# A change to a kernel

A Trainium2 kernel in raw Bass. Each change is traced through the code before it is run; then its result is given, and at the end why.

## The inputs

The reference program's inputs, by name, type and shape:

~~~text
x: float32 [4, 128, 512]
ctx_512: float32 [4, 2048, 256]
L0_xattn_Wq: float32 [512, 512]
L0_xattn_bq: float32 [512]
L0_xattn_Wk: float32 [256, 512]
L0_xattn_bk: float32 [512]
L0_xattn_Wv: float32 [256, 512]
L0_xattn_bv: float32 [512]
L0_attn_D: float32 [512]
L0_attn_Lambda_re: float32 [64]
L0_attn_Lambda_im: float32 [64]
L0_attn_log_dt: float32 [512]
L0_attn_W_re: float32 [512, 64]
L0_attn_W_im: float32 [512, 64]
L0_ffn_w_gate: float32 [512, 8]
L0_ffn_b_gate: float32 [8]
L0_ffn_W1: float32 [8, 512, 2048]
L0_ffn_b1: float32 [8, 2048]
L0_ffn_W2: float32 [8, 2048, 512]
L0_ffn_b2: float32 [8, 512]
~~~

## The kernel

This version passes the check below. Parts that the changes do not touch are left out, as marked.

~~~python
from contextlib import ExitStack
import concourse.bass as bass
from concourse import mybir
F32 = mybir.dt.float32
F32R = mybir.dt.float32r
I32 = mybir.dt.int32
U32 = mybir.dt.uint32
ALU = mybir.AluOpType
ACT = mybir.ActivationFunctionType
AX = mybir.AxisListType.X
P = 128
NB, LQ, D = 4, 128, 512
LK, DC = 2048, 256
NS = 64
NE, DM = 8, 2048
DCH, CCH, MCH = D // P, DC // P, DM // P
KCH = LK // P
NQ = 4
KPQ = KCH // NQ
AH, BL = 16, 8
HG = P // AH
CT = 4
TW = P // CT
MAXW = NE + (NB * LQ - NE) // TW
META = MAXW + 2
RING = 10
HALVES = [(p, h) for p in (0, 2, 1, 3, 4, 5, 7, 6, 8, 9, 10) for h in range(2)]
NSLOT = len(HALVES) + 1
UNITS = 8
HN = 1024 // CT
HC = HN // P
EPS = 1e-5
NO_TOKEN = 1024
ROUND = 1.5 * 2.0 ** 23
TWO_PI = 6.283185307179586
TABLES = {}
_at = 0
for _name, _n in (("ident", P), ("ones", P), ("cos_f", P), ("sin_f", P), ("cos_t", P), ("sin_t", P),
                  ("pick", P + BL - 1), ("own", HG), ("token", NB), ("earlier", P), ("iota", P), ("blocks", NB), ("rank_e", NE),
                  ("before_e", (NE + 1) * NE)):
    TABLES[_name] = (_at, _at + _n)
    _at += _n
TABLE_COLS = _at
COLS = 149
K1 = 16
WK = DC + 4
S_BANK = [0, 1, 2, 3]
T0, T1, T2, O_BANK = 4, 5, 6, 7
H_BANK, Y_BANK, PART_BANK = (1, 2), 0, (7, 5, 6)
SUMS = CT - 1
FILLS = [(S_BANK[d], ("wqk", d)) for d in range(DCH)]
FILLS += [((T0, T1, T2, O_BANK)[b], ("xnT", b)) for b in range(NB)] + [(S_BANK[3], ("bias",))]
FILLS += [(S_BANK[c], ("q", c)) for c in range(CCH)] + [(O_BANK, ("qb", 0))]
FILLS += [(S_BANK[j], ("s", 0, j)) for j in range(NQ)] + [(T0, ("qb", 1))]
for _b in range(NB - 1):
    for _j in range(NQ):
        FILLS += [((T1, T2)[_j % 2], ("pT", _b, _j)), (S_BANK[_j], ("s", _b + 1, _j))]
    FILLS.append((O_BANK, ("pv", _b)))
    if _b:
        FILLS += [(T0, ("anT", _b - 1)), (T0, ("av", _b - 1))]
FILLS += [(T1, ("pT", 3, 0)), (T2, ("pT", 3, 1)), (T0, ("anT", 2)), (T1, ("pT", 3, 2)), (O_BANK, ("pv", 3)),
          (T2, ("pT", 3, 3)), (T0, ("av", 2)), (T0, ("anT", 3)), (T0, ("av", 3))]
FILLS += [((*S_BANK, T1, T2)[_f % 6], ("k1", _f)) for _f in range(K1)]
FILLS += [(T1, ("uc", 0)), (T2, ("us", 0)), (T0, ("k2",)), (S_BANK[2], ("uc", 1)), (S_BANK[3], ("us", 1)),
          (S_BANK[0], ("k3", 0)), (S_BANK[1], ("k3", 1)), (O_BANK, ("uc", 2)), (T0, ("us", 2)), (S_BANK[0], ("y", 0)),
          (T1, ("uc", 3)), (T2, ("us", 3)), (S_BANK[1], ("y", 1)), (S_BANK[2], ("x2T", 0)), (S_BANK[3], ("y", 2)),
          (S_BANK[2], ("lg", 0)), (O_BANK, ("x2T", 1)), (T0, ("y", 3)), (O_BANK, ("lg", 1)), (T1, ("x2T", 2)),
          (T1, ("lg", 2)), (T2, ("x2T", 3)), (T2, ("lg", 3)), (S_BANK[0], ("route",)), (T0, ("hotT",)),
          *(((T1, T2, O_BANK, T0)[b], ("b2", b)) for b in range(NB))]
FILLS += [(S_BANK[c], ("xs", c)) for c in range(DCH)] + [(O_BANK, ("meta",))]
FILL_NO = {}
FILL_COUNT = [0] * 8
for _bank, _what in FILLS:
    FILL_COUNT[_bank] += 1
    FILL_NO[_what] = (_bank, FILL_COUNT[_bank])
def perceiver_layer(nc, x, ctx, ctx_turned, wq_t, wkb_t, bkq, wv, bv, log_dt, w_ri, lam, d_skip,
                    w_gate, b_gate, w1, b1, w2, b2, times, tables, out):
    sends_ahead = nc.dram_tensor("sends_ahead", (3, NB), F32, kind="Internal").ap()
    with ExitStack() as stack:
        def sb(name, shape, dt=F32):
            return stack.enter_context(nc.sbuf_tensor(name, shape, dt))
        def sem(name):
            return stack.enter_context(nc.semaphore(name))
        bank = stack.enter_context(nc.psum_tensor("bank", [P, 8, 512], F32))
        def next_at():
            return -(-nc.sbuf_base // 32) * 32
        ring_at = next_at()
        ring = sb("ring", [P, RING, 4096])
        x_ext = sb("x_ext", [P, NB, D + 2])
        x_sb = x_ext[:, :, 0:D]
        work_at = next_at()
        work = sb("work", [P, 4096])
# ... lines 93 to 104 left out
        def table(name):
            lo, hi = TABLES[name]
            return tab[:, lo:hi]
# ... lines 108 to 128 left out
        def by_heads(v):
            return v.rearrange("p a h -> p (a h)").rearrange("p (g n) -> p g n", n=4 * HG)
        a_mags = [by_heads(v) for v in (u_sb, b_tab[:, 0:4, :], b_tab[:, 4:8, :], b_tab[:, 0:4, :])]
        def heads(v):
            return v.rearrange("p (g h) -> p g h", h=HG)
        def steps_of(first, last):
            return slice(HG * first, HG * last)
        wk_at = 4 * D - DCH * WK
        wk_sb = late[:, wk_at:4 * D].rearrange("p (e c) -> p e c", e=DCH)
        spectra = [[half[:, i * D:(i + 1) * D] for i in range(4)] for half in (work[:, 2048:4096], probs)]
        xn2_t = wri[:, 1, :].rearrange("p (c n) -> p c n", c=DCH)
        wv_sb = hbuf[:].rearrange("p (c n) -> p c n", c=CCH)
# ... lines 141 to 144 left out
        xw = small[:, NE * MCH:NE * MCH + DCH * TW].rearrange("p (c n) -> p c n", c=DCH)
        y_pair = nc.alloc_sbuf_tensor_at("y_pair", [P, 4608], F32, offset=hbuf_at)
        y_out = [y_pair[0:TW, 512 + 3584 * i:1024 + 3584 * i] for i in range(2)]
        y_sum = tab[0:TW, P:P + D]
        meta_prob = small[:, 256:256 + META]
        meta_token = small[0:TW, 256 + META:256 + 2 * META].bitcast(U32)
        b2_sb, hot_t = wri[:, 0, :], kfreq[:, 0, 0:P]
        h_t = [hbuf[:, i * HN:(i + 1) * HN] for i in range(2)]
# ... lines 153 to 161 left out
        def col(n):
            _next[0] += n
            assert _next[0] <= COLS
            return cols[:, _next[0] - n:_next[0]]
        lam_c, decay, times_c = col(2), col(1), col(AH + BL + 3)
        step_l, phase_c = times_c[:, 0:AH + BL], times_c[:, AH + BL:]
        step_mag, step_ph = col(AH + BL), step_l
        bn6, mv = col(6), col(2 * NB)
        rstd, var_eps, m_half = col(NB), col(NB), col(NB)
# ... lines 171 to 177 left out
        spare = row_stats
        out_token = lam_c[0:TW, :].bitcast(U32)
        prob_now = col(1)
        logits = tab[:, TABLES["pick"][0]:TABLES["pick"][0] + NB * NE].rearrange("p (b e) -> p b e", e=NE)
        rt0 = TABLES["cos_f"][0]
        def route(i, n):
            return tab[:, rt0 + i:rt0 + i + n]
# ... lines 185 to 206 left out
        def spread(at, n):
            return hbuf[:, at:at + NB * n].rearrange("p (b n) -> p b n", b=NB)
# ... lines 209 to 215 left out
        d_sb = kfreq[0:1, 1, :]
        filled = [sem(f"bank{k}_filled") for k in range(8)]
        drained = [sem(f"bank{k}_drained") for k in range(8)]
        place_loaded = [sem(f"place{k}_loaded") for k in range(NSLOT)]
        ctx_loaded = [sem(f"ctx{k}_loaded") for k in range(4)]
# ... lines 221 to 229 left out
        dve_step = sem("dve_step")
# ... lines 231 to 248 left out
        xw_ready = sem("xw_ready")
        stages_done = sem("stages_done")
        h_turned = [sem(f"h{s}_turned") for s in range(2)]
        h_biased = [sem(f"h{s}_biased") for s in range(2)]
        h_relu = [sem(f"h{s}_relu") for s in range(2)]
        prob_set = sem("prob_set")
        y_part_ready, y_summed = sem("y_part_ready"), sem("y_summed")
        send_turn, rows_sent = sem("send_turn"), [sem(f"rows{i}_sent") for i in range(2)]
        rows_written, prob_ready = sem("rows_written"), sem("prob_ready")
        def weight_room(j):
            if j % NSLOT == len(HALVES):
                return x_ext[:].rearrange("p b n -> p (b n)")[:, 0:2048]
            p, h = HALVES[j % NSLOT]
            place = ring[:, p, :] if p < RING else work[:]
            return place[:, h * 2048:(h + 1) * 2048]
        def weight_loaded(eng, j):
            eng.wait_ge(place_loaded[j % NSLOT], 16 * (j // NSLOT + 1))
        def after_fill(eng, what):
            b, n = FILL_NO[what]
            eng.wait_ge(filled[b], n)
        def after_read(eng, what):
            b, n = FILL_NO[what]
            eng.wait_ge(drained[b], n)
        def may_fill(eng, what):
            b, n = FILL_NO[what]
            if n > 1:
                eng.wait_ge(drained[b], n - 1)
            return bank[:, b, :]
        def did_fill(ins, what):
            ins.then_inc(filled[FILL_NO[what][0]], 1)
        def may_read(eng, what):
            after_fill(eng, what)
            return bank[:, FILL_NO[what][0], :]
        def did_read(ins, what):
            ins.then_inc(drained[FILL_NO[what][0]], 1)
        def sorted_tokens(eng, c, copy):
            src = may_read(eng, ("xs", c))
            did_read(copy(xs_t[:, c, 0:NB * P], src), ("xs", c))
        def window_row(offset, i):
            return nc.s_assert_within(offset + i * TW, 0, NB * P,
                                      skip_runtime_bounds_check_because="windows cover only the tokens there are")
        def first_layer(e, s, k):
            return weight_room(UNITS * e + 2 * s + k).rearrange("p (d m) -> p d m", d=2)
        def second_layer(e, s, c):
            return weight_room(UNITS * e + 4 + 2 * s + c).rearrange("p (j n) -> p j n", j=CT)
        block = stack.enter_context(nc.Block())
        @block.sync
        def _(sp):
            sp.dma_start(dt_sb, log_dt.partition_broadcast(P)).then_inc(params_loaded, 16)
            sp.dma_start(wk_sb, wkb_t).then_inc(qk_loaded, 16)
            def load_wq(d):
                sp.dma_start(wq_sb[:, d, :, :], wq_t[d]).then_inc(wq_loaded[d], 16)
            def load_x(b):
                sp.dma_start(x_sb[:, b, :], x[b * P:(b + 1) * P, :]).then_inc(x_loaded[b], 16)
# ... lines 303 to 311 left out
            def load_turned(b):
                sp.dma_start(ctx_t[b], ctx_turned[b].rearrange("(c p) n -> p c n", p=P)) \
                    .then_inc(ctx_loaded[2 * (b % 2)], 16)
            def load_context(b):
                sp.dma_start(ring[:, 2 * (b % 2) + 1, :], ctx[b].rearrange("(p k) c -> p (k c)", p=P)) \
                    .then_inc(ctx_loaded[2 * (b % 2) + 1], 16)
# ... lines 318 to 333 left out
            def load_unit(j):
                e, u = divmod(j, UNITS)
                src = w1[e, u] if u < 4 else w2[e, u - 4]
                dst = weight_room(j)
                sp.dma_start(dst, src).then_inc(place_loaded[j % NSLOT], 16)
# ... lines 339 to 357 left out
            last = [sp.value_load(win_i[0:1, e + 1:e + 2], min_val=0, max_val=MAXW) for e in range(NE)]
            for j in range(NSLOT, NE * UNITS):
                e, u = divmod(j - NSLOT, UNITS)
                sp.wait_ge(stages_done, UNITS * last[e] + u + 1)
                weight_loaded(sp, j - NSLOT)
                load_unit(j)
        @block.scalar
        def _(act):
            act.dma_start(lam_c, lam).then_inc(params_loaded, 16)
            act.dma_start(times_c, times).then_inc(params_loaded, 16)
            act.dma_start(bkq_sb, bkq.rearrange("(e p) k -> p e k", p=P)).then_inc(bkq_loaded, 16)
            act.dma_start(wg_sb[:], w_gate.rearrange("(c p) e -> p c e", p=P)).then_inc(gate_loaded, 16)
            act.dma_start(bg_sb[:], b_gate.partition_broadcast(P)).then_inc(gate_loaded, 16)
            act.wait_ge(params_loaded, 48)
            act.activation(decay, lam_c[:, 0:1], ACT.Exp).then_inc(dt_ready, 1)
            act.activation(dt_sb, dt_sb, ACT.Exp).then_inc(dt_ready, 1)
            act.wait_ge(dt_ready, 2)
            act.wait_ge(step_ph_ready, 1)
            def turns(first, last):
                for i in range(first, last):
                    if i < AH:
                        dst, shift = a_tab[:, :, steps_of(i, i + 1)], phase_c[:, 0:1]
                    else:
                        dst, shift = heads(b_sin1[:, i - AH, :]), phase_c[:, 1:2]
                    ins = act.activation(dst, heads(dt_sb), ACT.Identity, scale=step_ph[:, i:i + 1], bias=shift)
                    if i % 2:
                        ins.then_inc(turns_ready, 1)
            def a_sines(i):
                act.wait_ge(a_phase_ready, 2 * i + 2)
                sines = a_tab[:, :, steps_of(max(4 * i, 1), 4 * i + 4)]
                act.activation(sines, sines, ACT.Sin, scale=-TWO_PI).then_inc(a_sin_ready, 1)
            def b_sines(i):
                act.wait_ge(b_turned_ready, 2 * i + 2)
                sines = b_sin1[:, max(4 * i, 1):4 * i + 4, :]
                act.activation(sines, sines, ACT.Sin, scale=-TWO_PI).then_inc(b_sin_ready, 1)
                act.wait_ge(half_ready, 2)
                sines = b_sin2[:, max(4 * i, 1):4 * i + 4, :]
                act.activation(sines, sines, ACT.Sin, scale=-TWO_PI, bias=quarter).then_inc(b_sin_ready, 1)
            def weights_copy(d):
                src = may_read(act, ("wqk", d))
                act.activation(wqk[:, d, :], src[:, 0:DC], ACT.Identity)
                did_read(act.activation(wqb[:, d:d + 1], src[:, DC:DC + 1], ACT.Identity), ("wqk", d))
            def turned_rows(b):
                src = may_read(act, ("xnT", b))
                did_read(act.activation(xn1_t[:, :, b * P:(b + 1) * P], src.rearrange("p (c n) -> p c n", c=DCH),
                                        ACT.Identity), ("xnT", b))
            turns(1, AH)
            for d in range(DCH):
                weights_copy(d)
            turned_rows(1)
            turned_rows(3)
            src = may_read(act, ("bias",))
            did_read(act.activation(qbias, src[:, 0:3], ACT.Identity), ("bias",))
            a_sines(0)
            after_read(act, ("bias",))
            src = may_read(act, ("q", 0))
            did_read(act.activation(q_t[:, 0, :], src, ACT.Identity, bias=qbias[:, 0:1]), ("q", 0))
            turns(AH + 1, AH + BL // 2)
            a_sines(1)
            a_sines(2)
            turns(AH + BL // 2, AH + BL)
            a_sines(3)
            def softmax_exp(b, j):
                if j == 0:
                    act.wait_ge(rmax_ready, b + 1)
                if b > 0:
                    after_fill(act, ("pT", b - 1, j))
                src = may_read(act, ("s", b, j))
                did_read(act.activation(probs[:, j * 512:(j + 1) * 512], src, ACT.Exp,
                                        bias=nbias[:, b:b + 1], accum_out=rsum[:, NQ * b + j:NQ * b + j + 1]),
                         ("s", b, j))
            def turned_gate_rows(b):
                src = may_read(act, ("x2T", b))
                if b > 0:
                    after_fill(act, ("lg", b - 1))
                did_read(act.activation(xn2_t, src.rearrange("p (c n) -> p c n", c=DCH), ACT.Identity), ("x2T", b))
            def a_magnitudes(first, last):
                act.wait_ge(step_mag_ready, 1)
                for step in range(first, last):
                    i = step // 4
                    if step == 12:
                        act.wait_ge(a_mags_used, 2)
                    k = step % 4
                    ins = act.activation(a_mags[i][:, :, steps_of(k, k + 1)], heads(dt_sb), ACT.Exp,
                                         scale=step_mag[:, step:step + 1])
                    if step % 4 == 3:
                        ins.then_inc(a_mags_ready, 1)
            def b_magnitudes(first, last):
                act.wait_ge(a_mags_used, 3 if first >= 4 else 4)
                for k in range(first, last):
                    if k == 0:
                        act.wait_ge(wri_loaded, 16)
                        act.activation(b_tab[0:NS, 0, :], wri[0:NS, 0, :], ACT.Identity)
                        ins = act.activation(b_tab[NS:P, 0, :], wri[NS:P, 1, :], ACT.Identity, scale=-1.0)
                    else:
                        ins = act.activation(b_tab[:, k, :], dt_sb, ACT.Exp, scale=step_mag[:, AH + k:AH + k + 1])
                    if k % 4 == 3:
                        ins.then_inc(b_mags_ready, 1)
            def turned_probs(b, j):
                src = may_read(act, ("pT", b, j))
                if b > 0:
                    after_fill(act, ("pv", b - 1))
                did_read(act.activation(probs_t[:, KPQ * j:KPQ * j + KPQ, :],
                                        src.rearrange("p (k n) -> p k n", k=KPQ), ACT.Identity),
                         ("pT", b, j))
            softmax_exp(0, 0)
# ... lines 464 to 506 left out
            act.wait_ge(b_phase_ready, BL // 2)
            act.activation(pick_r[:], table("pick"), ACT.Identity).then_inc(pick_ready, 1)
            after_fill(act, ("pv", 3))
            for q in range(K1 // 2):
                for f in (2 * q, 2 * q + 1):
                    after_read(act, ("k1", f))
                n = D * 2 // K1
                act.activation(k_hi[:, :, n * q:n * (q + 1)], k_parts[:, :, n * q:n * (q + 1)], ACT.Identity) \
                    .then_inc(k_hi_ready, 1)
            src = may_read(act, ("k3", 1))
            did_read(act.activation(kfreq[:, 1, :], src, ACT.Identity), ("k3", 1))
            def rows_high(b):
                act.wait_ge(xn2_ready, b + 1)
                act.activation(xn2_hi[b], xn2[:, b, :], ACT.Identity).then_inc(xn2_hi_ready, 1)
            for b in range(NB):
                turned_gate_rows(b)
                rows_high(b)
            after_fill(act, ("k3", 1))
            act.dma_start(b1_sb, b1).then_inc(bias_loaded, 16)
            act.wait_ge(lsub_ready, 1)
            act.activation(lexp, lsub, ACT.Exp).then_inc(lexp_ready, 1)
            src = may_read(act, ("hotT",))
            did_read(act.activation(hot_t, src[:, 0:P], ACT.Identity), ("hotT",))
            act.wait_ge(windows_ready, 2)
            bounds = [act.value_load(win_i[0:1, e:e + 1], min_val=0, max_val=MAXW) for e in range(2)]
            offset = act.value_load(off_i[0:1, 0:1], min_val=0, max_val=NB * P)
            for c in range(0, DCH, 2):
                sorted_tokens(act, c, lambda dst, src: act.activation(dst, src, ACT.Identity))
            def output_moved(w, k):
                act.wait_ge(stages_done, UNITS * w + UNITS)
                act.wait_ge(prob_set, w + 1)
                act.wait_ge(y_summed, SUMS * w + (SUMS if k == 1 else k))
                act.wait_ge(drained[PART_BANK[k - 1]], FILL_COUNT[PART_BANK[k - 1]])
                rows = slice(k * TW, (k + 1) * TW)
                act.activation(y_sum if k == 1 else bank[0:TW, PART_BANK[k - 1], :], bank[rows, Y_BANK, :], ACT.Identity, scale=prob_now[rows]) \
                    .then_inc(y_part_ready, 1)
            def hidden_relu(e, w, s):
                for c in range(HC):
                    act.wait_ge(h_biased[s], HC * w + c + 1)
                    here = h_t[s][:, c * P:(c + 1) * P]
                    act.activation(here, here, ACT.Relu).then_inc(h_relu[s], 1)
            act.wait_ge(bias_loaded, 16)
            for c in range(DCH):
                after_read(act, ("xs", c))
            act.wait_ge(pad_ready, 1)
            for e in range(NE):
                if e > 0:
                    bounds.append(act.value_load(win_i[0:1, e + 1:e + 2], min_val=0, max_val=MAXW))
                    offset = act.value_load(off_i[0:1, e:e + 1], min_val=0, max_val=NB * P)
                with act.If(bounds[e] < bounds[e + 1]):
                    with act.Fori(bounds[e], bounds[e + 1]) as w:
                        first_row = window_row(offset, w - bounds[e])
                        act.wait_ge(stages_done, UNITS * w + 4)
                        act.activation(xw, xs_t[:, :, bass.ds(first_row, TW)], ACT.Identity).then_inc(xw_ready, 1)
                        output_moved(w, 1)
                        output_moved(w, 2)
                        output_moved(w, 3)
                        hidden_relu(e, w, 0)
                        hidden_relu(e, w, 1)
            for k in range(1, CT):
                output_moved(bounds[NE], k)
        @block.vector
        def _(dve):
            steps = [0]
            def link(ins):
                steps[0] += 1
                ins.then_inc(dve_step, 1)
                dve.wait_ge(dve_step, steps[0])
            dve.memset(m_half, -0.5).then_inc(half_ready, 1)
            dve.memset(quarter, TWO_PI / 4).then_inc(half_ready, 1)
            dve.wait_ge(dt_ready, 2)
            dve.tensor_scalar(step_mag, step_l, decay, -1.0, ALU.mult, ALU.mult).then_inc(step_mag_ready, 1)
            dve.tensor_scalar(step_ph, step_l, lam_c[:, 1:2], 1.0 / TWO_PI, ALU.mult, ALU.mult) \
                .then_inc(step_ph_ready, 1)
            def phases(turns, whole, n, ready):
                dve.wait_ge(turns_ready, n)
                if n > 1:
                    dve.wait_ge(*((a_phase_ready, n - 1) if n <= AH // 2 + 1 else (b_phase_ready, n - AH // 2 - 1)))
                link(dve.tensor_scalar(whole, turns, ROUND, ROUND, ALU.add, ALU.subtract))
                dve.tensor_tensor(turns, whole, turns, ALU.subtract).then_inc(ready, 1)
            def a_phases(i):
                first, last = max(2 * i, 1), 2 * i + 2
                phases(a_tab[:, :, steps_of(first, last)], by_group[:, :, steps_of(0, last - first)], i + 1, a_phase_ready)
            def b_phases(i):
                first, last = max(2 * i, 1), 2 * i + 2
                phases(b_sin1[:, first:last, :], round_v[:, 0:last - first, :], AH // 2 + i + 1, b_phase_ready)
            def b_turned(i):
                dve.wait_ge(b_phase_ready, i + 1)
                here = b_sin1[:, max(2 * i, 1):2 * i + 2, :]
                dve.scalar_tensor_tensor(out=b_sin2[:, max(2 * i, 1):2 * i + 2, :], in0=here, scalar=-0.25, in1=here,
                                         op0=ALU.is_lt, op1=ALU.add).then_inc(b_turned_ready, 1)
            norms = [0]
            def norm_stats(tiles):
                first = max(norms[0] - 1, 0) % NB
                norms[0] += 1
                for i, t in enumerate(tiles, first):
                    if norms[0] == 1:
                        dve.wait_ge(x_loaded[t], 16)
                    link(dve.bn_stats(bn6, x_sb[:, t, :]))
                    link(dve.bn_aggr(mv[:, 2 * i:2 * i + 2], bn6))
                var = mv.rearrange("p (t k) -> p t k", k=2)[:, first:first + len(tiles), 1:2]
                dve.tensor_scalar(var_eps[:, first:first + len(tiles)].unsqueeze(2), var, EPS, None, ALU.add) \
                    .then_inc(var_ready, 1)
                return norms[0], first
            def normalized(which, tiles, dst, ready):
                number, first = which
                dve.wait_ge(rstd_ready, number)
                for i, t in enumerate(tiles):
                    k = first + i
                    ins = dve.tensor_scalar(dst[i], x_sb[:, t, :], mv[:, 2 * k:2 * k + 1], rstd[:, k:k + 1],
                                            ALU.subtract, ALU.mult)
                    ins.then_inc(ready, 1)
            a_phases(0)
            which = norm_stats(range(NB))
            dve.wait_ge(bkq_loaded, 16)
            link(dve.tensor_tensor(bkq_prod, bkq_sb[:, :, 0], bkq_sb[:, :, 1], ALU.mult))
            dve.tensor_reduce(bkq_sum, bkq_prod, AX, ALU.add).then_inc(bkq_ready, 1)
            a_phases(1)
# ... lines 625 to 641 left out
            def quarter_max(b, j):
                src = may_read(dve, ("s", b, j))
                return dve.tensor_reduce(qmax[:, NQ * b + j:NQ * b + j + 1], src, AX, ALU.max)
            def row_bias(b):
                link(dve.tensor_reduce(rmax, qmax[:, NQ * b:NQ * b + NQ], AX, ALU.max))
                link(dve.tensor_tensor(rmax_q, rmax, q_bk[:, b:b + 1], ALU.add))
                dve.tensor_tensor(nbias[:, b:b + 1], q_bk[:, b:b + 1], rmax_q, ALU.subtract).then_inc(rmax_ready, 1)
            def a_table(i):
                dve.wait_ge(a_mags_ready, i + 1)
                dve.wait_ge(a_sin_ready, i + 1)
                first = 1 if i == 0 else 0
                rows = a_tab[:, :, steps_of(4 * i + first, 4 * i + 4)]
                dve.tensor_tensor(rows, rows, a_mags[i][:, :, steps_of(first, 4)], ALU.mult).then_inc(a_mags_used, 1)
            def fine(i):
                return slice(max(4 * i, 1), 4 * i + 4)
            def b_weighted(i, k):
                sines = (b_sin1, b_sin2)[k][:, fine(i), :]
                dve.wait_ge(wri_loaded, 16)
                dve.wait_ge(b_sin_ready, 2 * i + k + 1)
                return dve.tensor_tensor(sines, sines, wri[:, k, :].unsqueeze(1).to_broadcast([P, sines.shape[1], D]),
                                         ALU.mult)
            def b_sum(i):
                rows = fine(i)
                return dve.tensor_tensor(b_sin1[:, rows, :], b_sin1[:, rows, :], b_sin2[:, rows, :], ALU.add)
            def b_table(i):
                rows = fine(i)
                dve.wait_ge(b_mags_ready, 2 - i)
                dve.tensor_tensor(b_tab[:, rows, :], b_tab[:, rows, :], b_sin1[:, rows, :], ALU.mult) \
                    .then_inc(b_tab_ready, 1)
            def kernel_part(f):
                own = table("own").unsqueeze(1).unsqueeze(1).to_broadcast([P, 4, BL, HG])
                src = may_read(dve, ("k1", f)).rearrange("p (g b two h) -> p g b two h", g=4, b=BL, two=2)
                g, two = 4 * (f // 2), f % 2
                if f == 0:
                    dve.wait_ge(b_tab_ready, 2)
                dst = k_parts.rearrange("p b (g two h) -> p g b two h", two=2, h=HG)[:, g:g + 4, :, two, :]
                did_read(dve.tensor_tensor(dst, src[:, :, :, two, :], own, ALU.mult), ("k1", f))
            def part_heads(q):
                n = D * 2 // K1
                return slice(n * q, n * (q + 1))
            def part_low(q):
                dve.wait_ge(k_hi_ready, q + 1)
                heads_q = part_heads(q)
                dve.tensor_tensor(k_lo[:, :, heads_q], k_parts[:, :, heads_q], k_hi[:, :, heads_q], ALU.subtract) \
                    .then_inc(k_lo_ready, 1)
            def kernel_in_time():
                src = may_read(dve, ("k2",))
                did_read(dve.tensor_copy(k_time, src), ("k2",))
            def kernel_in_frequency():
                src = may_read(dve, ("k3", 0))
                did_read(dve.tensor_copy(kfreq[:, 0, :], src), ("k3", 0))
            def attention_out(b):
                src = may_read(dve, ("pv", b))
                link(dve.tensor_reduce(rtot, rsum[:, NQ * b:NQ * b + NQ], AX, ALU.add))
                link(dve.reciprocal(rtot, rtot))
                if b == 0:
                    after_fill(dve, ("qb", 1))
                did_read(dve.tensor_scalar(an, src[:, 0:DC], rtot, None, ALU.mult), ("pv", b))
            def values_turned(b):
                src = may_read(dve, ("anT", b))
                did_read(dve.tensor_copy(an_t, src[:, 0:DC].rearrange("p (c n) -> p c n", c=CCH)), ("anT", b))
            def values_added(b):
                dve.wait_ge(bias_added_to[b], 16)
                src = may_read(dve, ("av", b))
                did_read(dve.tensor_tensor(x_sb[:, b, :], src, x_sb[:, b, :], ALU.add), ("av", b))
                after_read(dve, ("av", b))
                return norm_stats([b])
            def values_normalized(b, which):
                normalized(which, [b], [u_sb[:, b, :]], u_ready)
            def freq_reads(b):
                uc, us = may_read(dve, ("uc", b)), may_read(dve, ("us", b))
                kc, ks = kfreq[:, 0, :], kfreq[:, 1, :]
                cos1, cos2, sin1, sin2 = spectra[b % 2]
                if b == 0:
                    after_read(dve, ("k3", 0))
                    after_read(dve, ("k3", 1))
                dve.tensor_tensor(cos1, uc, kc, ALU.mult)
                did_read(dve.tensor_tensor(sin2, uc, ks, ALU.mult), ("uc", b))
                dve.scalar_tensor_tensor(out=cos2, in0=us, scalar=-1.0, in1=ks, op0=ALU.mult, op1=ALU.mult)
                did_read(dve.tensor_tensor(sin1, us, kc, ALU.mult), ("us", b))
            def time_reads(b):
                src = may_read(dve, ("y", b))
                did_read(dve.tensor_tensor(x_sb[:, b, :], src, x_sb[:, b, :], ALU.add), ("y", b))
                after_read(dve, ("y", b))
                return norm_stats([b])
            def time_normalized(b, which):
                normalized(which, [b], [xn2[:, b, :]], xn2_ready)
            def gate_reads(b):
                dve.wait_ge(gate_loaded, 32)
                src = may_read(dve, ("lg", b))
                did_read(dve.tensor_tensor(logits[:, b, :], src[:, 0:NE], bg_sb[:], ALU.add), ("lg", b))
# ... lines 733 to 824 left out
            def rows_low(b):
                dve.wait_ge(xn2_hi_ready, b + 1)
                dve.wait_ge(xn2_ready, b + 1)
                dve.tensor_tensor(xn2_lo[b], xn2[:, b, :], xn2_hi[b], ALU.subtract).then_inc(xn2_lo_ready, 1)
# ... lines 829 to 838 left out
            def per_e(v):
                return v.unsqueeze(2).to_broadcast([P, NB, NE])
            after_read(dve, ("lg", 3))
            link(dve.tensor_reduce(lmax, logits, AX, ALU.max))
            link(dve.tensor_tensor(first, logits, per_e(lmax), ALU.is_equal))
            link(dve.tensor_tensor(first, first, table("rank_e").unsqueeze(1).to_broadcast([P, NB, NE]), ALU.mult))
            link(dve.tensor_reduce(fmax, first, AX, ALU.max))
            dve.tensor_tensor(hot, first, per_e(fmax), ALU.is_equal).then_inc(hot_ready, 1)
# ... lines 847 to 855 left out
            before = table("before_e").rearrange("p (e f) -> p e f", f=NE)
            link(dve.tensor_tensor(cum_prod, before, counts.unsqueeze(1).to_broadcast([P, NE + 1, NE]), ALU.mult))
            link(dve.tensor_reduce(off9, cum_prod, AX, ALU.add))
            dve.tensor_scalar(nwin, counts, TW / 2 - 0.5, 1.0 / TW, ALU.add, ALU.mult)
            after_read(dve, ("route",))
            link(dve.tensor_tensor(slot_e, slot_e, off9[:, 0:NE].unsqueeze(1).to_broadcast([P, NB, NE]), ALU.add))
            link(dve.tensor_tensor(slot_e, slot_e, hot, ALU.mult))
            link(dve.tensor_reduce(slot, slot_e, AX, ALU.add))
            link(dve.tensor_tensor(slot_k, slot.unsqueeze(2).to_broadcast([P, NB, NB]),
# ... lines 865 to 871 left out
            link(dve.tensor_scalar(nwin, nwin, ROUND, None, ALU.subtract))
            link(dve.tensor_tensor(cum_prod, before, nwin.unsqueeze(1).to_broadcast([P, NE + 1, NE]), ALU.mult))
            link(dve.tensor_reduce(cum9, cum_prod, AX, ALU.add))
            dve.tensor_copy(win_i, cum9).then_inc(windows_ready, 1)
            dve.tensor_copy(off_i, off9[:, 0:NE]).then_inc(windows_ready, 1)
            dve.memset(spare[:, 0:1], 0.0).then_inc(stages_done, UNITS)
            dve.memset(spare[:, 1:2], 0.0).then_inc(y_summed, SUMS)
            dve.wait_ge(lexp_ready, 1)
            link(dve.tensor_reduce(psum_e, lexp, AX, ALU.add))
            dve.reciprocal(prob, psum_e).then_inc(prob_ready, 1)
            def per_w(v):
                return v.unsqueeze(2).to_broadcast([P, NB, META])
            link(dve.scalar_tensor_tensor(out=cum9[:, 0:NE], in0=cum9[:, 0:NE], scalar=TW, in1=off9[:, 0:NE],
                                          op0=ALU.mult, op1=ALU.subtract))
            link(dve.tensor_tensor(ahead_e, hot, cum9[:, 0:NE].unsqueeze(1).to_broadcast([P, NB, NE]), ALU.mult))
            link(dve.tensor_reduce(ahead, ahead_e, AX, ALU.add))
            link(dve.scalar_tensor_tensor(out=ahead, in0=ahead, scalar=TW, in1=slot, op0=ALU.add, op1=ALU.add))
            link(dve.scalar_tensor_tensor(out=from_window,
                                          in0=table("iota")[:, 0:META].unsqueeze(1).to_broadcast([P, NB, META]),
                                          scalar=-float(TW), in1=per_w(ahead), op0=ALU.mult, op1=ALU.add))
            link(dve.tensor_scalar(in_window, from_window, float(TW), None, ALU.is_lt))
            link(dve.scalar_tensor_tensor(out=in_window, in0=from_window, scalar=0.0, in1=in_window,
                                          op0=ALU.is_ge, op1=ALU.mult))
            link(dve.tensor_tensor(row_in, in_window, from_window, ALU.mult))
            link(dve.tensor_reduce(row_of, row_in, AX, ALU.add))
            dve.tensor_tensor(row_hot.rearrange("p b (j n) -> p b j n", j=CT),
                              table("iota")[:, 0:TW].unsqueeze(1).unsqueeze(1).to_broadcast([P, NB, CT, TW]),
                              row_of.unsqueeze(2).unsqueeze(2).to_broadcast([P, NB, CT, TW]), ALU.is_equal).then_inc(meta_ready, 1)
            dve.wait_ge(prob_ready, 1)
            dve.tensor_tensor(pairs[:, :, 0, :], in_window, per_w(prob), ALU.mult).then_inc(meta_ready, 1)
            dve.tensor_tensor(pairs[:, :, 1, :], in_window, per_w(table("token")), ALU.mult).then_inc(meta_ready, 1)
            after_fill(dve, ("b2", NB - 1))
            dve.memset(xs_t[:, :, NB * P:NB * P + TW], 0.0).then_inc(pad_ready, 1)
            dve.wait_ge(windows_ready, 2)
            bounds = [dve.value_load(win_i[0:1, e:e + 1], min_val=0, max_val=MAXW) for e in range(2)]
            def output_bias(b):
                src = may_read(dve, ("b2", b))
                did_read(dve.scalar_tensor_tensor(out=x_sb[:, b, :], in0=src, scalar=x_ext[:, b, D:D + 1], in1=x_sb[:, b, :],
                                                  op0=ALU.mult, op1=ALU.add), ("b2", b))
            output_bias(2)
            sorted_tokens(dve, 1, dve.tensor_copy)
# ... lines 913 to 917 left out
            dve.tensor_copy(meta_prob, src[:, 0:META])
            did_read(dve.tensor_scalar(meta_token, src[0:TW, META:2 * META], float(NO_TOKEN), None, ALU.add),
                     ("meta",))
            dve.wait_ge(bias_loaded, 16)
            after_read(dve, ("xs", 0))
            after_read(dve, ("meta",))
            def hidden_turned(e, w, s):
                for c in range(HC):
                    dve.wait_ge(stages_done, UNITS * w + UNITS + 2 * s + 2)
                    dve.transpose(h_t[s][:, c * P:(c + 1) * P], bank[:, H_BANK[s], c * P:(c + 1) * P]) \
                        .then_inc(h_turned[s], 1)
                    dve.wait_ge(h_turned[s], HC * w + c + 1)
                    here = h_t[s][:, c * P:(c + 1) * P].rearrange("p (q n) -> p q n", q=CT)
                    bias = b1_sb[:, e, 8 * s + CT * c:8 * s + CT * c + CT].unsqueeze(2)
                    dve.tensor_tensor(here, here, bias.to_broadcast([P, CT, TW]), ALU.add).then_inc(h_biased[s], 1)
            def prob_taken(w):
                dve.tensor_copy(prob_now, meta_prob[:, bass.ds(w, 1)]).then_inc(prob_set, 1)
            def output_summed(w, k):
                dve.wait_ge(y_summed, SUMS * w + SUMS + k)
                if k == 0:
                    dve.wait_ge(prob_set, w + 1)
                if k == SUMS - 1:
                    dve.wait_ge(rows_sent[0], 16 * (w // 2) + 16)
                    dve.wait_ge(rows_sent[1], 16 * ((w + 1) // 2) + 16)
                    dve.tensor_copy(out_token[:, bass.ds(w % 2, 1)], meta_token[:, bass.ds(w, 1)])
                dve.wait_ge(y_part_ready, SUMS * w + k + 1)
                if k == 0:
                    ins = dve.scalar_tensor_tensor(out=y_sum, in0=bank[0:TW, Y_BANK, :], scalar=prob_now[0:TW], in1=y_sum,
                                                   op0=ALU.mult, op1=ALU.add)
                else:
                    dst = y_pair[0:TW, bass.ds(3584 * (w % 2) + 512, 512)] if k == SUMS - 1 else y_sum
                    ins = dve.tensor_tensor(dst, bank[0:TW, PART_BANK[k], :], y_sum, ALU.add)
                ins.then_inc(y_summed, 1)
            for e in range(NE):
                if e > 0:
                    bounds.append(dve.value_load(win_i[0:1, e + 1:e + 2], min_val=0, max_val=MAXW))
                with dve.If(bounds[e] < bounds[e + 1]):
                    with dve.Fori(bounds[e], bounds[e + 1]) as w:
                        prob_taken(w)
                        output_summed(w, 0)
                        hidden_turned(e, w, 0)
                        output_summed(w, 1)
                        hidden_turned(e, w, 1)
                        output_summed(w, 2)
            prob_taken(bounds[NE])
            for k in range(SUMS):
                output_summed(bounds[NE], k)
            beyond = bounds[NE] + 1
            dve.wait_ge(rows_sent[0], 16 * (beyond // 2) + 16)
            dve.wait_ge(rows_sent[1], 16 * ((beyond + 1) // 2) + 16)
            dve.tensor_copy(out_token[:, bass.ds(beyond % 2, 1)], meta_token[:, bass.ds(beyond, 1)]).then_inc(y_summed, SUMS)
        @block.gpsimd
        def _(pool):
            def inverse_root(k):
                tiles = slice(0, NB) if k == 1 else slice((k - 2) % NB, (k - 2) % NB + 1)
                pool.wait_ge(var_ready, k)
                pool.tensor_tensor(rstd[:, tiles], var_eps[:, tiles], m_half[:, tiles], ALU.pow) \
                    .then_inc(rstd_ready, 1)
            pool.memset(a_tab[0:NS, :, steps_of(0, 1)], 1.0).then_inc(coarse_start, 1)
            pool.memset(a_tab[NS:P, :, steps_of(0, 1)], 0.0).then_inc(coarse_start, 1)
            pool.wait_ge(coarse_start, 2)
            pool.wait_ge(half_ready, 1)
            inverse_root(1)
            for i in range(3):
                pool.dma_start(sends_ahead[i:i + 1, :], m_half[0:1, :]).then_inc(rows_sent[(i + 1) // 2], 16)
            for b in range(NB):
                pool.wait_ge(xn1_ready, b + 1)
                pool.dma_start(x_sb[:, b, :], bv.partition_broadcast(P), accum_op=ALU.add).then_inc(bias_added_to[b], 16)
            for k in range(1, 2 * NB + 1):
                inverse_root(k + 1)
            pool.wait_ge(rows_written, 16 * NB)
            pool.wait_ge(windows_ready, 2)
            windows = pool.value_load(win_i[0:1, NE:NE + 1], min_val=0, max_val=MAXW)
            pool.tensor_tensor(rstd, m_half, m_half, ALU.mult).then_inc(send_turn, 1)
            with pool.Fori(0, (windows + 2) // 2) as i:
                for k in range(2):
                    pool.wait_ge(y_summed, SUMS * (2 * i + k) + 2 * SUMS)
                    pool.wait_ge(send_turn, 2 * i + k + 1)
                    pool.tensor_tensor(rstd, m_half, m_half, ALU.mult).then_inc(send_turn, 1)
                    pool.indirect_dma_start(out, bass.IndirectOffsetOnAxis(ap=out_token[:, k:k + 1], axis=0), y_out[k],
                                            None, bounds_check=NB * LQ - 1, oob_is_err=False, compute_op=ALU.add) \
                        .then_inc(rows_sent[k], 16)
            for i in range(2):
                pool.wait_ge(rows_sent[i], 16 * ((windows + 2) // 2) + 16 + 16 * i)
        @block.tensor
        def _(pe):
            def col_slice(c):
                return slice(c * P, (c + 1) * P)
            def keep_warm(n, row):
                for _ in range(n):
                    pe.matmul(bank[:, S_BANK[1], 0:row.shape[1]], row[:, 0:P], row, start=True, stop=True)
            pe.wait_ge(qk_loaded, 16)
            for d in range(DCH):
# ... lines 1011 to 1040 left out
            def key_bias(k, batches):
                dst = may_fill(pe, ("qb", k))
                for b in batches:
                    for d in range(DCH):
                        ins = pe.matmul(dst[:, b:b + 1], xn1_t[:, d, col_slice(b)], wqb[:, d:d + 1],
                                        start=d == 0, stop=d == DCH - 1)
                did_fill(ins, ("qb", k))
            key_bias(0, (0,))
            def scores(b, j):
                dst = may_fill(pe, ("s", b, j))
                if j == 0:
                    pe.wait_ge(ctx_loaded[2 * (b % 2)], 16 * (b // 2 + 1))
                for c in range(CCH):
                    if b == 0 and j == 0:
                        after_read(pe, ("q", c))
                    ins = pe.matmul(dst, q_t[:, c, col_slice(b)], ctx_t[b][:, c, 512 * j:512 * (j + 1)],
                                    start=c == 0, stop=c == CCH - 1)
                did_fill(ins, ("s", b, j))
            def turn_probs(b, j):
                after_read(pe, ("s", b, j))
                dst = may_fill(pe, ("pT", b, j))
                for k in range(KPQ):
                    ins = pe.transpose(dst[:, col_slice(k)], probs[:, col_slice(KPQ * j + k)], ident)
                did_fill(ins, ("pT", b, j))
            def probs_context(b, quarters=range(NQ)):
                for j in quarters:
                    if j == 0:
                        may_fill(pe, ("pv", b))
                        pe.wait_ge(ctx_loaded[2 * (b % 2) + 1], 16 * (b // 2 + 1))
                    dst = bank[:, O_BANK, 0:DC]
                    after_read(pe, ("pT", b, j))
                    for k in range(KPQ * j, KPQ * j + KPQ):
                        ins = pe.matmul(dst, probs_t[:, k, :], ctx_sb[b][:, k, :], start=k == 0, stop=k == KCH - 1)
                    if j == NQ - 1:
                        did_fill(ins, ("pv", b))
            def kernel_products(f):
                dst = may_fill(pe, ("k1", f))
                for i in range(4):
                    wide = 4 * (f // 2) + i
                    ins = pe.matmul(dst[:, i * P:(i + 1) * P], a_tab[:, 2 * wide + f % 2, :],
                                    b_tab[:, :, 2 * HG * wide:2 * HG * (wide + 1)], start=True, stop=True)
                did_fill(ins, ("k1", f))
            def kernel_in_time():
# ... lines 1084 to 1087 left out
                pe.wait_ge(k_hi_ready, K1 // 2)
                for half in (k_hi, k_lo):
                    if half is k_lo:
                        pe.wait_ge(k_lo_ready, K1 // 2)
                    for i in range(BL):
                        ins = pe.matmul(dst, pick_r[:, BL - 1 - i:BL - 1 - i + P], half[:, i, :],
                                        start=False, stop=half is k_lo and i == BL - 1)
                did_fill(ins, ("k2",))
            def kernel_in_frequency():
                after_read(pe, ("k2",))
                for i in range(2):
                    dst = may_fill(pe, ("k3", i))
                    did_fill(pe.matmul(dst, table(("cos_f", "sin_f")[i]), k_time, start=True, stop=True), ("k3", i))
            def turn_values(b):
                dst = may_fill(pe, ("anT", b))
                after_read(pe, ("pv", b))
                for c in range(CCH):
                    ins = pe.transpose(dst[:, col_slice(c)], an[:, col_slice(c)], ident)
                did_fill(ins, ("anT", b))
            def values(b):
                dst = may_fill(pe, ("av", b))
                pe.wait_ge(wv_loaded, 16)
                after_read(pe, ("anT", b))
                for c in range(CCH):
                    ins = pe.matmul(dst, an_t[:, c, :], wv_sb[:, c, :], start=c == 0, stop=c == CCH - 1)
                did_fill(ins, ("av", b))
            def to_frequency(b):
                pe.wait_ge(u_ready, b + 1)
                for what, name in ((("uc", b), "cos_f"), (("us", b), "sin_f")):
                    dst = may_fill(pe, what)
                    did_fill(pe.matmul(dst, table(name), u_sb[:, b, :], start=True, stop=True), what)
            def to_time(b):
                after_read(pe, ("uc", b))
                after_read(pe, ("us", b))
                dst = may_fill(pe, ("y", b))
                cos1, cos2, sin1, sin2 = spectra[b % 2]
                pe.matmul(dst, table("cos_t"), cos1, start=True, stop=False)
                pe.matmul(dst, table("cos_t"), cos2, start=False, stop=False)
                pe.matmul(dst, table("sin_t"), sin1, start=False, stop=False)
                did_fill(pe.matmul(dst, table("sin_t"), sin2, start=False, stop=True), ("y", b))
            def turn_gate_rows(b):
                pe.wait_ge(xn2_ready, b + 1)
                dst = may_fill(pe, ("x2T", b))
                for c in range(DCH):
                    ins = pe.transpose(dst[:, col_slice(c)], xn2[:, b, col_slice(c)], ident)
                did_fill(ins, ("x2T", b))
            def gate(b):
                dst = may_fill(pe, ("lg", b))
                pe.wait_ge(gate_loaded, 32)
                after_read(pe, ("x2T", b))
                for c in range(DCH):
                    ins = pe.matmul(dst[:, 0:NE], xn2_t[:, c, :], wg_sb[:, c, :], start=c == 0, stop=c == DCH - 1)
                did_fill(ins, ("lg", b))
# ... lines 1141 to 1205 left out
            for b in range(NB):
                dst = may_fill(pe, ("b2", b))
                rows = slice(b * TW, b * TW + NE)
                did_fill(pe.matmul(dst, hot_t[rows, :], b2_sb[rows, :], start=True, stop=True), ("b2", b))
            keep_warm(2, tab[:, 0:2 * P])
            def sorting(c, batches):
                for b in batches:
                    dst = may_fill(pe, ("xs", c)) if b == 0 else bank[:, S_BANK[c], :]
                    pe.wait_ge(onehot_ready, b + 1)
                    pe.wait_ge(xn2_lo_ready, b + 1)
                    pe.matmul(dst, xn2_hi[b][:, col_slice(c)], onehot[:, b, :], start=b == 0, stop=False)
                    ins = pe.matmul(dst, xn2_lo[b][:, col_slice(c)], onehot[:, b, :], start=False, stop=b == NB - 1)
                if b == NB - 1:
                    did_fill(ins, ("xs", c))
# ... lines 1220 to 1234 left out
            def hidden(e, w, s, k):
                weight_loaded(pe, UNITS * e + 2 * s + k)
                if s == 0 and k == 0:
                    pe.wait_ge(xw_ready, w + 1)
                for d in (2 * k, 2 * k + 1):
                    for j in range(CT):
                        ins = pe.matmul(bank[j * TW:(j + 1) * TW, H_BANK[s], 0:HN], xw[:, d, :],
                                        first_layer(e, s, k)[:, d % 2, j * HN:(j + 1) * HN],
                                        start=d == 0, stop=d == DCH - 1)
                ins.then_inc(stages_done, 1)
            def output(e, w, s, c):
                pe.wait_ge(h_relu[s], HC * w + c + 1)
                weight_loaded(pe, UNITS * e + 4 + 2 * s + c)
                if s == 0 and c == 0:
                    pe.wait_ge(y_summed, SUMS * w + SUMS + 1)
                    pe.wait_ge(y_part_ready, (CT - 1) * w + CT - 1)
                for j in range(CT):
                    ins = pe.matmul(bank[j * TW:(j + 1) * TW, Y_BANK, :], h_t[s][:, (CT * c + j) * TW:(CT * c + j + 1) * TW], second_layer(e, s, c)[:, j, :],
                                    start=s == 0 and c == 0, stop=s == 1 and c == HC - 1)
                ins.then_inc(stages_done, 1)
            for b in (Y_BANK, *H_BANK):
                pe.wait_ge(drained[b], FILL_COUNT[b])
            for e in range(NE):
                with pe.If(bounds[e] < bounds[e + 1]):
# ... lines 1259 to 1270 left out
    def put(name, value):
        lo, hi = TABLES[name]
        t[:, lo:hi] = value
# ... lines 1274 to 1290 left out
def time_tables():
    import numpy as np
    p = np.arange(P)
    times = np.tile(np.concatenate([BL * np.arange(AH), np.arange(BL)]), (P, 1))
    turns = np.where(p[:, None] < NS, [[0.25, 0.25, 0.5]], [[0.0, 0.5, 0.75]])
    return np.concatenate([times, turns], 1).astype(np.float32)
def kernel(**inputs):
# ... lines 1298 to 1328 left out
    args = [nc.dram_tensor(k, v.shape, mybir.dt.from_np(v.dtype), kind="ExternalInput").ap()
            for k, v in arrays.items()]
    out = nc.dram_tensor("out", (NB * LQ, D), F32, kind="ExternalOutput").ap()
# ... lines 1332 to 1335 left out
~~~

## The check

Each version is built for the chip and then run in the instruction-level simulator with its race detector on. The run must end, and the outputs must be finite and agree with the reference within bounds. A version can fail by a data race, a semaphore race, a deadlock, NaN or inf, wrong values, a read of memory that it has not written, or a refusal by the build. The simulator fills memory that was never written with NaN and refuses most reads of bytes that still belong to an earlier tile.

## Change 1, to the kernel above

~~~diff
--- before.py
+++ after.py
@@ -47,6 +47,7 @@
 S_BANK = [0, 1, 2, 3]
 T0, T1, T2, O_BANK = 4, 5, 6, 7
 H_BANK, Y_BANK, PART_BANK = (1, 2), 0, (7, 5, 6)
+END_BANKS = (PART_BANK, (7, 7, 3))
 SUMS = CT - 1
 FILLS = [(S_BANK[d], ("wqk", d)) for d in range(DCH)]
 FILLS += [((T0, T1, T2, O_BANK)[b], ("xnT", b)) for b in range(NB)] + [(S_BANK[3], ("bias",))]
@@ -401,11 +402,16 @@
                 src = may_read(act, ("xnT", b))
                 did_read(act.activation(xn1_t[:, :, b * P:(b + 1) * P], src.rearrange("p (c n) -> p c n", c=DCH),
                                         ACT.Identity), ("xnT", b))
-            turns(1, AH)
-            for d in range(DCH):
-                weights_copy(d)
+            turns(1, 6)
+            weights_copy(0)
+            weights_copy(1)
+            turns(6, 8)
+            weights_copy(2)
+            turns(8, 9)
+            weights_copy(3)
             turned_rows(1)
             turned_rows(3)
+            turns(9, AH)
             src = may_read(act, ("bias",))
             did_read(act.activation(qbias, src[:, 0:3], ACT.Identity), ("bias",))
             a_sines(0)
@@ -563,8 +569,17 @@
                         output_moved(w, 3)
                         hidden_relu(e, w, 0)
                         hidden_relu(e, w, 1)
-            for k in range(1, CT):
-                output_moved(bounds[NE], k)
+            act.wait_ge(stages_done, UNITS * bounds[NE] + UNITS)
+            act.wait_ge(prob_set, bounds[NE] + 1)
+            act.wait_ge(y_summed, SUMS * bounds[NE] + SUMS)
+            for b in (*PART_BANK, 3):
+                act.wait_ge(drained[b], FILL_COUNT[b])
+            for banks, half in zip(END_BANKS, (slice(0, D // 2), slice(D // 2, D))):
+                for k in range(1, CT):
+                    rows = slice(k * TW, (k + 1) * TW)
+                    dst = y_sum if k == 1 else bank[0:TW, banks[k - 1], :]
+                    act.activation(dst[:, half], bank[rows, Y_BANK, half], ACT.Identity, scale=prob_now[rows]) \
+                        .then_inc(y_part_ready, 1)
         @block.vector
         def _(dve):
             steps = [0]
@@ -960,8 +975,19 @@
                         hidden_turned(e, w, 1)
                         output_summed(w, 2)
             prob_taken(bounds[NE])
-            for k in range(SUMS):
-                output_summed(bounds[NE], k)
+            dve.wait_ge(rows_sent[0], 16 * (bounds[NE] // 2) + 16)
+            dve.wait_ge(rows_sent[1], 16 * ((bounds[NE] + 1) // 2) + 16)
+            dve.tensor_copy(out_token[:, bass.ds(bounds[NE] % 2, 1)], meta_token[:, bass.ds(bounds[NE], 1)])
+            dve.wait_ge(prob_set, bounds[NE] + 1)
+            for i, half in enumerate((slice(0, D // 2), slice(D // 2, D))):
+                dve.wait_ge(y_part_ready, SUMS * bounds[NE] + SUMS * i + 1)
+                link(dve.scalar_tensor_tensor(out=y_sum[:, half], in0=bank[0:TW, Y_BANK, half], scalar=prob_now[0:TW],
+                                              in1=y_sum[:, half], op0=ALU.mult, op1=ALU.add))
+                dve.wait_ge(y_part_ready, SUMS * bounds[NE] + SUMS * i + 2)
+                link(dve.tensor_tensor(y_sum[:, half], bank[0:TW, END_BANKS[i][1], half], y_sum[:, half], ALU.add))
+                dve.wait_ge(y_part_ready, SUMS * bounds[NE] + SUMS * i + 3)
+                dve.tensor_tensor(y_pair[0:TW, bass.ds(3584 * (bounds[NE] % 2) + 512 + half.start, D // 2)],
+                                  bank[0:TW, END_BANKS[i][2], half], y_sum[:, half], ALU.add).then_inc(y_summed, i + 1)
             beyond = bounds[NE] + 1
             dve.wait_ge(rows_sent[0], 16 * (beyond // 2) + 16)
             dve.wait_ge(rows_sent[1], 16 * ((beyond + 1) // 2) + 16)
~~~

### Trace

1. The hunks, in order.
   - Constants: `END_BANKS = (PART_BANK, (7, 7, 3))`, with `PART_BANK` = (7, 5, 6). PSUM banks 7, 5, 6 and newly 3 are named.
   - Scalar start: `turns(1, AH)` is split into `turns(1, 6)`, `(6, 8)`, `(8, 9)`, `(9, AH)`, placed between `weights_copy` and `turned_rows`. It touches `a_tab`, `turns_ready` and, through waits, wqk and xnT.
   - Scalar end: three `output_moved(bounds[NE], k)` calls become six half-width activations, with their waits gathered in front. They touch `y_sum`, banks 0, 5, 6, 7, 3 and `y_part_ready`.
   - Vector end: three `output_summed` calls become an out_token copy and six half-width sums. They touch `y_sum`, `y_pair`, `out_token`, `y_summed`, `dve_step`.

2. Turn counts. `if i % 2: ins.then_inc(turns_ready, 1)`: `turns(1, 6)` gives i=1,3,5, so 3. `turns(6, 8)` gives i=7, so 4. `turns(8, 9)` gives i=8, no increment. `turns(9, 16)` gives 9,11,13,15, so 8. `a_phases(i)` waits `turns_ready` i+1 for slices 2i and 2i+1: a_phases(4) needs 5, raised by turn 9, with turn 8 earlier on the same engine. Each slice is still written once, before the increment that covers it, in the same sequence as before.

3. Inputs of the moved turns: they read `dt_sb`, `step_ph` and `phase_c`. All three are also read by the later `turns(AH + 1, AH + BL // 2)`, and `dt_sb` later still by `a_magnitudes`, so they are alive. The turns write `a_tab`; the next reader is `a_phases`, which waits. Its layout relative to other tensors stands in left-out lines.

4. Does the delay form a cycle? ScalarE now raises `turns_ready` only to 4 before `turned_rows(1)` and `turned_rows(3)`. Those wait for xnT 1 and 3, filled by TensorE after rows normalized on VectorE. A cycle needs VectorE to wait for 5 or more before normalizing all rows. Printed: `a_phases(0)` (1), `norm_stats`, the bkq work, `a_phases(1)` (2). The next lines, 625 to 641, are left out; the order of `normalized` against a_phases(4) is not visible. Values up to 3 are served early, and 4 too, but 4 only if the wqk 0 and 1 fills arrive; those depend on DMA loads and TensorE, in lines partly left out. The risk remains unresolved, with nothing printed that closes a cycle. Downstream, `a_sines(0)` needs `a_phase_ready` 2, reachable with `turns_ready` 2.

5. Scalar end waits. Let n = `bounds[NE]`. The old calls waited `stages_done` 8n+8, `prob_set` n+1, `y_summed` 3n+3 for k=1 and k=3 (3n+2 for k=2), and the drained counts of banks 7, 5, 6. The new block waits 8n+8, n+1, 3n+3, and banks 7, 5, 6, 3. Is 3n+3 reachable before VectorE's end code? `y_summed` starts at 3, and each loop window adds 3, so it is 3n+3 after the loop. For n=8 that is 27. It is met, and it also certifies that the last window's reads of `y_sum`, bank 5 and bank 6 finished.

6. Banks used. Half 0 (columns 0:256): k=1 to `y_sum`, k=2 to bank 5, k=3 to bank 6. Half 1 (256:512): k=1 to `y_sum`, k=2 to `banks[1]` = 7, k=3 to `banks[2]` = 3. VectorE reads `END_BANKS[i][1]` and `[2]`: 5, 6, then 7, 3. The pairs match in bank, half and order. Bank 7 last held ("meta",) and bank 3 last held ("xs", 3); the `drained` waits on their full counts cover those readers. The printed expert stages use banks 0, 1, 2, and `keep_warm` uses bank 1, so TensorE leaves 3 and 7 alone in the printed lines.

7. Can the two engines collide in a bank? ScalarE reads bank 0 partitions 32 to 127 while VectorE may read bank 0 partitions 0 to 31. The Trainium skill's PSUM page says accesses to different quadrants of one bank may coincide. While VectorE reads bank 5, ScalarE may write 6, 7 or 3. While it reads 6, ScalarE is already past writing 6, since the wait is for that very increment. Half 1 would collide if it reused 5 or 6; it uses 7 and 3. In SBUF, ScalarE's half 1 writes `y_sum` columns 256:512 while VectorE works on 0:256. Disjoint.

8. `y_part_ready` by hand. The loop leaves 3n. ScalarE's six activations bring 3n+1 to 3n+6. VectorE waits 3n+1, 3n+2, 3n+3 for i=0, then 3n+4, 3n+5, 3n+6 for i=1. With n=8: 25..27, 28..30. All increments come from one engine with completion attached, in queue order. TensorE's own wait tops out at 3n, so the surplus misleads nobody.

9. `y_summed` by hand. VectorE's last sums carry `.then_inc(y_summed, i + 1)`: 1, then 2, so 3n+4 and 3n+6; the final copy adds `SUMS`, giving 3n+9. Pool waits `SUMS * (2 * i + k) + 2 * SUMS`: window index n needs 3n+6, and n+1 needs 3n+9. Could 3n+4 release a send early? Index n−1 needs 3n+3, already met, and index n needs 3n+6. The send of index n starts after both halves are written. Larger compute increments already occur in `then_inc(stages_done, UNITS)`.

10. The output buffer and tokens. The old k=2 sum waited `rows_sent[0]` 16*(n//2)+16 and `rows_sent[1]` 16*((n+1)//2)+16 before writing `out_token` and `y_pair`. The new lines take both waits first. For n=8: 80 and 80. Initial counts are 16 and 32; sends of indices 0,2,4,6 bring slot 0 to 80, and 1,3,5 bring slot 1 to 80. Index 6 needs `y_summed` 24, below 27, so no cycle arises. Slot n%2 is free. The out_token copy has no increment, but later VectorE instructions, strict FIFO, carry the `y_summed` increments that the send waits on, as the old form also did.

11. Dependencies inside VectorE. `prob_taken(n)` raises `prob_set` to n+1, and `dve.wait_ge(prob_set, bounds[NE] + 1)` precedes the scalar read. It overwrites `prob_now` after `output_summed(n-1, 2)` had waited for `y_part_ready` 3n, so the loop's ScalarE readers are done. The first two sums of each half pass through `link`, closing read-after-write on `y_sum`. `steps` is counted at Python trace time; no printed `link` call sits in the Fori body, so the counts stay exact.

12. Legality. Each sum has one PSUM input and `y_sum` in SBUF, both starting at partition 0; fp32 outputs go to SBUF. ScalarE writes fp32 into PSUM. `bass.ds(3584 * (n % 2) + 512 + half.start, 256)` stays within 4608: with slot 1 and half 1 it ends at 3584+512+512 = 4608. Values: each half gets row group 0 times prob plus groups 1, 2, 3, in the old order.

13. Weighing. No printed line shows a fault. The riskiest new access is ScalarE's half 1 write into banks 7 and 3 beside VectorE's sums; it is closed by `for b in (*PART_BANK, 3):` with the full drained counts and by the matching `END_BANKS` reads. The remaining doubt is a start-up deadlock or an aliasing hazard from the later turns, resting on left-out lines. A pass is the forecast.

Verdict before the run: it passes the check (chance of passing: 82 in 100).

### Result

The version passed the check.

## Why change 1 passed

A near version failed with a data race:

~~~text
PsumBankConflict: PSUM bank conflict (core 0): DVE READ(bank) and the earlier Activation WRITE(bank) both use PSUM bank 5, partitions 0-31, and nothing orders them: the earlier instruction is Activation instruction #285 and engine DVE is only synchronized with Activation instructions through #282.
Prior Instruction I-1385 : ACT Activation out=[dt.float32@bank_set+2816:[[4096, 32], [1, 256]]] in=[dt.float32@bank_set+262400:[[4096, 32], [1, 256]], 0, dt.float32@cols_set+9680:[[149, 32], [1, 1]], 0] func=ActivationFunctionType.Identity  update:S[y_part_ready]++1
[cut]
~~~

From that version to this one:

~~~diff
--- before.py
+++ after.py
@@ -48,4 +48,5 @@
 T0, T1, T2, O_BANK = 4, 5, 6, 7
 H_BANK, Y_BANK, PART_BANK = (1, 2), 0, (7, 5, 6)
+END_BANKS = (PART_BANK, (7, 7, 3))
 SUMS = CT - 1
 FILLS = [(S_BANK[d], ("wqk", d)) for d in range(DCH)]
@@ -572,8 +573,10 @@
             act.wait_ge(prob_set, bounds[NE] + 1)
             act.wait_ge(y_summed, SUMS * bounds[NE] + SUMS)
-            for half in (slice(0, D // 2), slice(D // 2, D)):
+            for b in (*PART_BANK, 3):
+                act.wait_ge(drained[b], FILL_COUNT[b])
+            for banks, half in zip(END_BANKS, (slice(0, D // 2), slice(D // 2, D))):
                 for k in range(1, CT):
                     rows = slice(k * TW, (k + 1) * TW)
-                    dst = y_sum if k == 1 else bank[0:TW, PART_BANK[k - 1], :]
+                    dst = y_sum if k == 1 else bank[0:TW, banks[k - 1], :]
                     act.activation(dst[:, half], bank[rows, Y_BANK, half], ACT.Identity, scale=prob_now[rows]) \
                         .then_inc(y_part_ready, 1)
@@ -982,8 +985,8 @@
                                               in1=y_sum[:, half], op0=ALU.mult, op1=ALU.add))
                 dve.wait_ge(y_part_ready, SUMS * bounds[NE] + SUMS * i + 2)
-                link(dve.tensor_tensor(y_sum[:, half], bank[0:TW, PART_BANK[1], half], y_sum[:, half], ALU.add))
+                link(dve.tensor_tensor(y_sum[:, half], bank[0:TW, END_BANKS[i][1], half], y_sum[:, half], ALU.add))
                 dve.wait_ge(y_part_ready, SUMS * bounds[NE] + SUMS * i + 3)
                 dve.tensor_tensor(y_pair[0:TW, bass.ds(3584 * (bounds[NE] % 2) + 512 + half.start, D // 2)],
-                                  bank[0:TW, PART_BANK[2], half], y_sum[:, half], ALU.add).then_inc(y_summed, i + 1)
+                                  bank[0:TW, END_BANKS[i][2], half], y_sum[:, half], ALU.add).then_inc(y_summed, i + 1)
             beyond = bounds[NE] + 1
             dve.wait_ge(rows_sent[0], 16 * (beyond // 2) + 16)
~~~

The riskiest place is the end block on ScalarE, which runs ahead of VectorE: nothing makes its second-half writes wait for VectorE's first-half reads. The line that keeps this right is `END_BANKS = (PART_BANK, (7, 7, 3))`. Half 0 goes through banks 5 and 6, half 1 through 7 and 3.

The near version used `PART_BANK[k - 1]` for both halves. Its message names an ACT write at `bank_set+2816`, which is 5·512 + 256: bank 5, columns 256 to 511, the k=2 move of half 1. VectorE's read of bank 5, likely the half 0 sum, had waited only for `SUMS * i + 2`, the half 0 k=2 move; that fits "through #282" against #285. The columns were disjoint, but the bank and partitions 0-31 were shared. The message states that rule, and the PSUM page agrees: two engines may not touch one bank and quadrant together, even at different addresses.

In the passing version, bank 7 or 3 is read only after the `y_part_ready` increment that follows its write. `for b in (*PART_BANK, 3):` with full drained counts covers their earlier readers. Bank 0 is read by both engines in different quadrants. The pass is the simulator's; a chip run was not run.

The trace in hindsight. The forecast was right. Steps 6 and 7 decided it: they matched the bank pairs 5, 6 and 7, 3 on both engines and noted that half 1 "would collide if it reused 5 or 6", which is the near version's fault. The recounted values agree: `y_part_ready` 25 to 30, `y_summed` 27 at the loop's end and sends needing 30 and 33 for n=8, rows_sent 80 and 80. Step 4 rested on lines 625 to 641, left out; the pass settles that the later turns cause no deadlock in the simulator. The aliasing doubt in step 3 is settled the same way, for this run only.

To carry over. When a PSUM hand-off between ScalarE and VectorE is split into column halves so that one engine runs ahead, check that the halves use different banks or quadrants, or that a wait separates them; disjoint columns of one bank are not enough.
